# A change to a kernel

A Trainium2 kernel in raw Bass. Each change is traced through the code before it is run; then its result is given, and at the end why.

## The kernel

This version passes the check below.

~~~python
from contextlib import ExitStack
import concourse.bass as bass
from concourse import mybir
F32 = mybir.dt.float32
F32R = mybir.dt.float32r
ALU = mybir.AluOpType
ACT = mybir.ActivationFunctionType
AX = mybir.AxisListType
def metaformer_kernel(nc, x, w_d, w_u, w_r, w_l, router_w, router_b, expert_w, expert_b, out):
    B, C, H, W = x.shape
    TAPS = w_d.shape[-1]
    E = expert_w.shape[0]
    P = 2 * C
    HP, WP = H // 2, W // 2
    SH = TAPS // 2 + 1
    SHIFTS = [0, -1, 1, -2, 2]
    TAPE = TAPS + 1
    G = 2
    BG = B // G
    REG = B * W
    NV, NH = BG * WP, HP * BG
    CH = 4
    BC = B // CH
    NC = REG // CH
    TN = 128
    TILES = -(-REG // TN)
    TAIL = REG - (TILES - 1) * TN
    NG = TILES * 2
    BIG = 1.0e30
    ctx = ExitStack()
    with ctx:
        def sb(name, shape, dt=F32):
            return ctx.enter_context(nc.sbuf_tensor(name, shape, dt))
        def sem(name):
            return ctx.enter_context(nc.semaphore(name))
        act_buf = sb("act_buf", [P, HP * REG])
        rows = act_buf[:, :].rearrange("p (h b w) -> p h b w", h=H, b=B)
        cols = act_buf[:, :].rearrange("p (j b w) -> p j b w", j=HP, b=B)
        x_in = sb("x_in", [P, 2, B, W])
        parts = sb("parts", [P, 2 * 2 * REG], F32R)
        nwv = SH * P
        vw = parts[:, 0:4 * nwv].rearrange("p (k l s m) -> p k l s m", k=2, l=2, s=SH)
        NPAD = BG * (WP + 2)
        carry = parts[:, 4 * nwv:4 * nwv + 2 * G * NPAD].rearrange("p (l g b w) -> p l g b w", l=2, g=G, b=BG)
        tok = parts[:, :].rearrange("p (s q n) -> p s q n", s=2, q=2)
        NSM = NG * E
        scratch = sb("scratch", [P, 2 * E * P + 9 * NSM])
        raw_w = scratch[:, 0:4 * C * TAPS].rearrange("p (k n) -> p k n", k=4)
        tape = act_buf[:, (HP * REG - 4 * C * TAPE):].rearrange("p (k t c) -> p k t c", k=4, t=TAPE)
        new_row = scratch[:, 0:2 * 2 * G * NV].rearrange("p (a q g n) -> p a q g n", a=2, q=2, g=G)
        sm = scratch[:, 2 * E * P:].rearrange("p (k n e) -> p k n e", k=9, e=E)
        logit, hit, first, rest, second, gate1, gate2 = (sm[:, k] for k in range(7))
        gate = [sm[:, 7], sm[:, 8]]
        late = sb("late", [P, SH * 2 * P])
        hw = late[:, 0:2 * nwv].rearrange("p (k s m) -> p k s m", k=2, s=SH)
        more = sb("more", [P, E * P])
        gated = [scratch[:, 0:E * P], scratch[:, E * P:2 * E * P], late[:, 0:E * P], more[:, :]]
        gated = [g.rearrange("p (e m) -> p e m", e=E) for g in gated]
        early = act_buf[:, (HP - 8) * REG:(HP - 8) * REG + 3 * 4 * NC].rearrange("p (k b n) -> p k b n", k=3, b=4)
        kbuf = sb("kbuf", [P, G, HP, BG])
        sq = sb("sq", [P, 2, NC])
        lnv = sb("lnv", [P, 2, NC])
        rstd = sb("rstd", [P, 2, NC])
        xn = sb("xn", [P, 1, NC])
        ident = sb("ident", [P, P])
        mean_w = sb("mean_w", [P, P])
        center_w = sb("center_w", [P, P])
        eps_c = sb("eps_c", [P, 2])
        rank_w = sb("rank_w", [P, NG, E])
        ew = sb("ew", [P, E * C + E])
        eb = sb("eb", [P, E * C + E])
        em = sb("em", [P, 2, E * C], F32R)
        rm = sb("rm", [P, 2, E], F32R)
        best = sb("best", [P, 6, NG])
        banks = [ctx.enter_context(nc.psum_tensor(f"bank{i}", [P, 512], F32)) for i in range(8)]
        CONV = [0, 1]
        CEN, VAR = [2, 3], [4, 5]
        OUTS = [[0, 1], [2, 3]]
        TLN = [4, 5]
        LOG = TLN[0]
        SUM = [6, 7]
        ACT_TILES = (0, 2, 4, 6, 7, 8, 9, 11)
        LAG = 2
        SEQ = 2 * TILES
        def gates(engine, j, p, q):
            mine = [(a, b) for a in range(TILES) for b in range(2) if (a in ACT_TILES and b == 1) == (engine == "act")]
            return len(mine) * j + sum(m <= (p, q) for m in mine)
        def stage_of(k):
            k = k % SEQ
            return k % 4 if k < SEQ - 6 else (k - (SEQ - 6)) % 3
        def stage(slot, p):
            return gated[stage_of(TILES * slot + p)]
        def stage_age(slot, p):
            k = TILES * slot + p
            return next(d for d in range(1, SEQ) if stage_of(k - d) == stage_of(k))
        def later(n):
            return not isinstance(n, int) or n > 0
        s_wraw_v = sem("s_wraw_v")
        s_wraw_h = sem("s_wraw_h")
        s_eraw = sem("s_eraw")
        s_x = [sem("s_x0"), sem("s_x1")]
        s_id0 = sem("s_id0")
        s_id = sem("s_id")
        s_cst = sem("s_cst")
        s_tape0 = sem("s_tape0")
        s_tape = sem("s_tape")
        s_wt = sem("s_wt")
        s_wh = sem("s_wh")
        s_wv = sem("s_wv")
        s_cmean = sem("s_cmean")
        s_em = sem("s_em")
        s_d = sem("s_d")
        s_sq = sem("s_sq")
        s_v = sem("s_v")
        s_ln = sem("s_ln")
        s_r = sem("s_r")
        s_xn = sem("s_xn")
        s_h = [sem(f"s_h{g}") for g in range(G)]
        s_l = [sem(f"s_l{g}") for g in range(G)]
        s_mm = [sem(f"s_mm{g}") for g in range(G)]
        s_new = [sem(f"s_new{g}") for g in range(G)]
        s_trv = sem("s_trv")
        s_tra = sem("s_tra")
        s_k = [sem(f"s_k{g}") for g in range(G)]
        s_hm = [sem(f"s_hm{g}") for g in range(G)]
        s_cb = [sem(f"s_cb{g}") for g in range(G)]
        s_t = sem("s_t")
        s_d2 = sem("s_d2")
        s_sq2 = sem("s_sq2")
        s_v2 = sem("s_v2")
        s_ln2 = sem("s_ln2")
        s_r2 = sem("s_r2")
        s_xn2 = sem("s_xn2")
        s_th = sem("s_th")
        s_tl = sem("s_tl")
        s_lt = sem("s_lt")
        s_sm = sem("s_sm")
        s_ex = sem("s_ex")
        s_p = sem("s_p")
        s_g = sem("s_g")
        s_ga = sem("s_ga")
        s_ps = sem("s_ps")
        s_y = sem("s_y")
        s_o = sem("s_o")
        s_out = sem("s_out")
        block = ctx.enter_context(nc.Block())
        def pair_view(dram, j, q):
            return dram.rearrange("b c (j q) w -> q j c b w", q=2)[q, j]
        def load_conv(engine, k, w):
            for q in range(2):
                engine.dma_start(raw_w[q * C:(q + 1) * C, k], w.rearrange("o i a b -> o (i a b)")).then_inc(s_wraw_v if k < 2 else s_wraw_h, 16)
        @block.sync
        def _(sp):
            def load(j, slot):
                for q in range(2):
                    sp.dma_start(x_in[q * C:(q + 1) * C, slot], pair_view(x, j, q)).then_inc(s_x[slot], 16)
            load(0, 0)
            load(1, 1)
            load_conv(sp, 2, w_r)
            load_conv(sp, 3, w_l)
            for q in range(2):
                half = slice(q * C, (q + 1) * C)
                sp.dma_start(ew[half, 0:E * C].rearrange("p (e c) -> p e c", e=E),
                              expert_w.rearrange("e d c -> d e c")).then_inc(s_eraw, 16)
                sp.dma_start(ew[half, E * C:], router_w).then_inc(s_eraw, 16)
            sp.dma_start(eb[:, 0:E * C],
                          expert_b.rearrange("(o e) c -> o (e c)", o=1).broadcast_to([P, E * C])).then_inc(s_eraw, 16)
            sp.dma_start(eb[:, E * C:], router_b.rearrange("(o e) -> o e", o=1).broadcast_to([P, E])).then_inc(s_eraw, 16)
            with sp.Fori(1, HP // 2) as i:
                for slot in range(2):
                    sp.wait_ge(s_d, 2 * CH * i - CH + CH * slot)
                    load(2 * i + slot, slot)
            for slot in range(2):
                sp.wait_ge(s_d, CH * (HP - 1 + slot))
                load(slot, slot)
            def store(j):
                sp.wait_ge(s_o, 2 + TILES * (j + 1))
                for q in range(2):
                    sp.dma_start(pair_view(out, j, q), cols[q * C:(q + 1) * C, j]).then_inc(s_out, 16)
            def reload(j, slot):
                sp.wait_ge(s_t, CH * (j - 1))
                load(j, slot)
            reload(2, 0)
            with sp.Fori(0, HP // 2 - 2) as i:
                for slot in range(2):
                    reload(2 * i + slot + 3, 1 - slot)
                    store(2 * i + slot)
            reload(HP - 1, 1)
            for j in range(HP - 4, HP):
                store(j)
            sp.wait_ge(s_out, HP * 32)
        @block.gpsimd
        def _(pool):
            nc.gpsimd.memset(ident[:, :], 0.0).then_inc(s_id0, 1)
            pool.wait_ge(s_id0, 1)
            nc.gpsimd.affine_select(out=ident[:, :], in_=ident[:, :], compare_op=ALU.not_equal, fill=1.0,
                                    base=0, pattern=[[-1, P]], channel_multiplier=1).then_inc(s_id, 1)
            def residual(j, slot, c):
                t = cols[:, j, c * BC:(c + 1) * BC]
                nc.gpsimd.tensor_tensor(t, t, x_in[:, slot, c * BC:(c + 1) * BC], ALU.add).then_inc(s_t, 1)
            def pair_sums(j, slot, p):
                pool.wait_ge(s_g, gates("dve", j, p, 1))
                if p in ACT_TILES:
                    pool.wait_ge(s_ga, gates("act", j, p, 1))
                buf = stage(slot, p)
                nc.gpsimd.tensor_tensor(buf[:, 0:4], buf[:, 0:4], buf[:, 4:8], ALU.add).then_inc(s_ps, 1)
            def region(j, slot, ahead, visit):
                for p in range(TILES):
                    if ahead is not None and p in (6, 8, 10, 12):
                        if p == 6:
                            pool.wait_ge(s_x[slot], 32 * (HP // 2 + visit))
                        residual(ahead, slot, p // 2 - 3)
                    if j is not None:
                        pair_sums(j, slot, p)
            for g in range(G):
                pool.wait_ge(s_cb[g], 2 * W - 2)
            region(None, 0, 0, 1)
            region(None, 1, 1, 1)
            region(0, 0, 2, 2)
            with pool.Fori(1, HP // 2 - 1) as i:
                region(2 * i - 1, 1, 2 * i + 1, i + 1)
                region(2 * i, 0, 2 * i + 2, i + 2)
            region(HP - 3, 1, HP - 1, HP // 2)
            region(HP - 2, 0, None, None)
            region(HP - 1, 1, None, None)
        SMN = 19
        GAP_STEP = 12
        STEP_AT = [(7, 1), (7, 2), (8, 0), (8, 1), (8, 2), (9, 0), (9, 1), (9, 2), (10, 0), (10, 1), (10, 2),
                   (10, 2), (11, 0), (11, 1), (11, 1), (11, 2), (11, 2), (12, 0), (12, 1)]
        EXP_TILE = STEP_AT[GAP_STEP - 1][0] + 1
        NCST = 4 + E + 2 + 1
        @block.scalar
        def _(act):
            load_conv(act, 0, w_d)
            load_conv(act, 1, w_u)
            nc.scalar.preload_act_table_set("natural_log_exp_and_others")
            def square(n, b):
                act.wait_ge(s_d, n + 1)
                act.activation(sq[:, b], banks[CEN[b]][:, 0:NC], ACT.Square).then_inc(s_sq, 1)
            def inv_std(n, b):
                act.wait_ge(s_v, n + 1)
                act.wait_ge(s_xn, n + 1)
                act.activation(lnv[:, b], banks[VAR[b]][:, 0:NC], ACT.Ln, bias=eps_c[:, 0:1]).then_inc(s_ln, 1)
                act.wait_ge(s_ln, n + 1)
                act.activation(rstd[:, b], lnv[:, b], ACT.Exp, scale=-0.5).then_inc(s_r, 1)
            act.wait_ge(s_cst, NCST)
            for k in range(2 * CH + 2):
                if k < 2 * CH:
                    act.wait_ge(s_d, k + 1)
                    act.activation(early[:, 0, k % 4], banks[k % 4][:, 0:NC], ACT.Square).then_inc(s_sq, 1)
                if k >= 2:
                    act.wait_ge(s_v, k - 1)
                    if k >= 6:
                        act.wait_ge(s_xn, k - 3)
                    act.activation(early[:, 1, (k - 2) % 4], banks[4 + (k - 2) % 4][:, 0:NC], ACT.Ln,
                                   bias=eps_c[:, 0:1]).then_inc(s_ln, 1)
                    act.wait_ge(s_ln, k - 1)
                    act.activation(early[:, 2, (k - 2) % 4], early[:, 1, (k - 2) % 4], ACT.Exp,
                                   scale=-0.5).then_inc(s_r, 1)
            for n in range(8):
                k = n // 2
                act.wait_ge(s_wt, n + 1)
                lo, hi = (0, 4) if n % 2 == 0 else (4, SH)
                dst = vw[:, k, 0, lo:hi] if k < 2 else hw[:, k - 2, lo:hi]
                act.activation(dst, banks[n][:, 0:(hi - lo) * P].rearrange("p (s m) -> p s m", m=P),
                               ACT.Copy).then_inc(s_wh, 1)
            act.wait_ge(s_xn, 2 + 2 * CH)
            for g in range(G):
                act.activation(carry[:, 0, g, :, 1:WP + 1],
                               rows[:, 0, g * BG:(g + 1) * BG], ACT.Copy).then_inc(s_h[g], 1)
            def down_round(t, g):
                act.wait_ge(s_new[g], t)
                act.activation(carry[:, 0, g, :, 1:WP + 1],
                               rows[:, t, g * BG:(g + 1) * BG], ACT.Copy).then_inc(s_h[g], 1)
            def down_pair(i, norm):
                for m in range(CH):
                    if norm:
                        square(CH * (i + 2) + m, m % 2)
                    down_round(2 * i + 1 + m // G, m % G)
                    if norm:
                        inv_std(CH * (i + 2) + m, m % 2)
            with act.Fori(0, (HP - 2) // 2) as i:
                for u in range(2):
                    down_pair(2 * i + u, True)
            down_pair(HP - 2, False)
            for g in range(G):
                down_round(H - 1, g)
            def round_row(t, par, q):
                for g in range(G):
                    act.wait_ge(s_new[g], t)
                    act.activation(carry[:, 0, g, :, 1:WP + 1],
                                   new_row[:, par, q, g].rearrange("p (b w) -> p b w", b=BG), ACT.Copy).then_inc(s_h[g], 1)
            def move_cross(j, par):
                for g in range(G):
                    for q in range(2):
                        dst = cols[q * C:(q + 1) * C, j, g * BG:(g + 1) * BG].rearrange("p b (w a) -> p b w a", a=2)[:, :, :, 1 - q]
                        src = new_row[(1 - q) * C:(2 - q) * C, par, q, g].rearrange("p (b w) -> p b w", b=BG)
                        act.activation(dst, src, ACT.Copy).then_inc(s_tra, 1)
            round_row(H, 1, 0)
            act.wait_ge(s_trv, G)
            move_cross(HP - 1, 1)
            with act.Fori(0, (HP - 2) // 2) as i:
                for par in range(2):
                    t = 4 * i + 2 * par + H + 1
                    round_row(t, par, 1)
                    round_row(t + 1, par, 0)
                    move_cross(HP - 2 - par - 2 * i, par)
            round_row(2 * H - 3, 0, 1)
            for g in range(G):
                act.wait_ge(s_new[g], 2 * H - 2)
            move_cross(0, 0)
            def copy_back(u, w):
                for g in range(G):
                    act.wait_ge(s_k[g], u + 1)
                    act.activation(cols[:, :, g * BG:(g + 1) * BG, w], kbuf[:, g], ACT.Copy).then_inc(s_cb[g], 1)
            with act.Fori(1, W) as u:
                copy_back(u, u)
            with act.Fori(W, 2 * W - 2) as u:
                w = u * -1 + (2 * W - 2)
                copy_back(u, w)
            def norm_square(j, c):
                act.wait_ge(s_d2, CH * j + c + 1)
                act.activation(sq[:, c % 2], banks[TLN[c % 2]][:, 0:NC], ACT.Square).then_inc(s_sq2, 1)
            def norm_std(j, c):
                n = CH * j + c
                act.wait_ge(s_v2, n + 1)
                act.activation(lnv[:, c % 2], banks[TLN[1 - c % 2]][:, 0:NC], ACT.Ln, bias=eps_c[:, 1:2]).then_inc(s_ln2, 1)
                act.wait_ge(s_ln2, n + 1)
                act.activation(rstd[:, c % 2], lnv[:, c % 2], ACT.Exp, scale=-0.5).then_inc(s_r2, 1)
            def first_part(j, slot, c):
                act.wait_ge(s_xn2, CH * j + c + 1)
                if c == 0 and later(j - 1):
                    act.wait_ge(s_p, 2 * TILES * (j - 1))
                for q in range(2):
                    half = slice(q * C, (q + 1) * C)
                    act.activation(tok[half, slot, q, c * NC:(c + 1) * NC], xn[half, 0], ACT.Identity,
                                   bias=1.0).then_inc(s_th, 1)
            def exponential(j):
                act.wait_ge(s_sm, SMN * j + GAP_STEP)
                act.activation(best[:, 3], best[:, 2], ACT.Exp).then_inc(s_ex, 1)
            def gate_odd(j, slot, p):
                n = TILES * j + p
                act.wait_ge(s_sm, SMN * (j + 1))
                if later(n - stage_age(slot, p) + 1):
                    act.wait_ge(s_y, n - stage_age(slot, p) + 1)
                act.wait_ge(s_p, 2 * n + 2)
                for e in range(E):
                    last = act.activation(stage(slot, p)[:, e, C:P], banks[OUTS[(TILES * slot + p) % 2][1]][:, e * C:(e + 1) * C],
                                          ACT.Copy, scale=gate[slot][:, 2 * p + 1, e:e + 1])
                last.then_inc(s_ga, 1)
            def region(j, slot, now, ahead):
                for p in range(TILES):
                    if now is not None:
                        if p in (0, 2, 4):
                            first_part(now, 1 - slot, p // 2 + 1)
                        if p in (0, 2):
                            norm_square(now, p // 2 + 2)
                        if p in (1, 3):
                            norm_std(now, (p + 3) // 2)
                        if p == EXP_TILE:
                            exponential(now)
                    if ahead is not None:
                        if p == 9:
                            norm_square(ahead, 0)
                        if p == 10:
                            norm_std(ahead, 0)
                        if p == 11:
                            first_part(ahead, slot, 0)
                            norm_square(ahead, 1)
                        if p == 12:
                            norm_std(ahead, 1)
                    if j is not None and p in ACT_TILES:
                        gate_odd(j, slot, p)
            region(None, 0, None, 0)
            region(None, 1, 0, 1)
            region(0, 0, 1, 2)
            with act.Fori(1, HP // 2 - 1) as i:
                region(2 * i - 1, 1, 2 * i, 2 * i + 1)
                region(2 * i, 0, 2 * i + 1, 2 * i + 2)
            region(HP - 3, 1, HP - 2, HP - 1)
            region(HP - 2, 0, HP - 1, None)
            region(HP - 1, 1, None, None)
        @block.vector
        def _(dve):
            nc.vector.memset(best[:, :, :], 0.0).then_inc(s_xn, 2)
            for edge in (0, WP + 1):
                for k in range(2):
                    nc.vector.memset(carry[:, k, :, :, edge].bitcast(F32), 0.0).then_inc(s_tape0, 1)
            for q in range(2):
                nc.vector.memset(tape[q * C:(q + 1) * C, :, (1 - q) * TAPS], 0.0).then_inc(s_tape0, 1)
            nc.vector.memset(lnv[:, 0, 0:1], 0.0).then_inc(s_o, 2)
            nc.vector.memset(lnv[:, 0, 1:2], 0.0).then_inc(s_tra, 1)
            for g in range(G):
                nc.vector.memset(lnv[:, 1, g:g + 1], 0.0).then_inc(s_cb[g], 1)
            for q in range(2):
                for a in range(2):
                    nc.vector.memset(mean_w[q * C:(q + 1) * C, a * C:(a + 1) * C],
                                     1.0 / C if a == q else 0.0).then_inc(s_cst, 1)
            for e in range(E):
                nc.vector.memset(rank_w[:, :, e], float(E - e)).then_inc(s_cst, 1)
            nc.vector.memset(eps_c[:, 0:1], 1.0e-6).then_inc(s_cst, 1)
            nc.vector.memset(eps_c[:, 1:2], 1.0e-5).then_inc(s_cst, 1)
            dve.wait_ge(s_id, 1)
            dve.wait_ge(s_cst, 4)
            nc.vector.tensor_tensor(center_w[:, :], ident[:, :], mean_w[:, :], ALU.subtract).then_inc(s_cst, 1)
            dve.wait_ge(s_wraw_v, 4 * 16)
            dve.wait_ge(s_tape0, 6)
            def space_taps(k):
                for q in range(2):
                    nc.vector.tensor_copy(tape[q * C:(q + 1) * C, k, q:q + TAPS],
                                          raw_w[q * C:(q + 1) * C, k].rearrange("p (c t) -> p t c", t=TAPS)).then_inc(s_tape, 1)
            space_taps(0)
            space_taps(1)
            def normalise_rows(n, b, j, c, centred=None, inv=None):
                if centred is None:
                    centred, inv = banks[CEN[b]][:, 0:NC], rstd[:, b]
                dve.wait_ge(s_r, n + 1)
                for q in range(2):
                    for a in range(2):
                        half = slice(q * C, (q + 1) * C)
                        src = centred[half].rearrange("p (b w a) -> p b w a", b=BC, a=2)[:, :, :, a]
                        scl = inv[half].rearrange("p (b w a) -> p b w a", b=BC, a=2)[:, :, :, a]
                        last = nc.vector.tensor_tensor(rows[a * C:(a + 1) * C, 2 * j + q, c * BC:(c + 1) * BC],
                                                       src, scl, ALU.mult)
                last.then_inc(s_xn, 1)
            for k in range(2 * CH):
                normalise_rows(k, k % 4, k // CH, k % CH, banks[k % 4][:, 0:NC], early[:, 2, k % 4])
            dve.wait_ge(s_wraw_h, 4 * 16)
            space_taps(2)
            space_taps(3)
            for n in range(4):
                lo, hi = (0, 4) if n % 2 == 0 else (4, SH)
                dve.wait_ge(s_wh, n + 1)
                nc.vector.tensor_tensor(vw[:, n // 2, 1, lo:hi], banks[n][:, 0:(hi - lo) * P].rearrange("p (s m) -> p s m", m=P),
                                        vw[:, n // 2, 0, lo:hi].bitcast(F32), ALU.subtract).then_inc(s_wv, 1)
            for g in range(G):
                dve.wait_ge(s_h[g], 1)
                nc.vector.tensor_tensor(carry[:, 1, g, :, 1:WP + 1], rows[:, 0, g * BG:(g + 1) * BG],
                                        carry[:, 0, g, :, 1:WP + 1].bitcast(F32),
                                        ALU.subtract).then_inc(s_l[g], 1)
            dve.wait_ge(s_cmean, 1)
            dve.wait_ge(s_eraw, 6 * 16)
            nc.vector.tensor_tensor(ew[:, 0:E * C], ew[:, 0:E * C], banks[SUM[0]][:, 0:E * C], ALU.subtract).then_inc(s_em, 1)
            nc.vector.tensor_tensor(ew[:, E * C:], ew[:, E * C:], banks[SUM[1]][:, 0:E], ALU.subtract).then_inc(s_em, 1)
            dve.wait_ge(s_em, 2)
            nc.vector.scalar_tensor_tensor(ew[:, :], eb[:, :], 1.0 / C, ew[:, :], ALU.mult, ALU.add).then_inc(s_em, 1)
            dve.wait_ge(s_em, 3)
            nc.vector.tensor_copy(em[:, 0], ew[:, 0:E * C]).then_inc(s_em, 1)
            nc.vector.tensor_copy(rm[:, 0], ew[:, E * C:]).then_inc(s_em, 1)
            dve.wait_ge(s_em, 5)
            nc.vector.tensor_tensor(em[:, 1], ew[:, 0:E * C], em[:, 0].bitcast(F32), ALU.subtract).then_inc(s_em, 1)
            nc.vector.tensor_tensor(rm[:, 1], ew[:, E * C:], rm[:, 0].bitcast(F32), ALU.subtract).then_inc(s_em, 1)
            def down_step(t, g, between):
                row = rows[:, t, g * BG:(g + 1) * BG]
                conv = banks[CONV[g]][:, 0:NV].rearrange("p (b w) -> p b w", b=BG)
                dve.wait_ge(s_mm[g], t)
                nc.vector.scalar_tensor_tensor(row, conv, 0.0, row, ALU.max, ALU.add).then_inc(s_new[g], 1)
                between()
                dve.wait_ge(s_h[g], t + 1)
                nc.vector.tensor_tensor(carry[:, 1, g, :, 1:WP + 1], row,
                                        carry[:, 0, g, :, 1:WP + 1].bitcast(F32), ALU.subtract).then_inc(s_l[g], 1)
            def down_pair(i, before, norm):
                for m in range(CH):
                    def between():
                        if m == 0 and before:
                            normalise_rows(CH * (i + 1) + CH - 1, 1, i + 1, CH - 1)
                        if m > 0 and norm:
                            normalise_rows(CH * (i + 2) + m - 1, (m - 1) % 2, i + 2, m - 1)
                    down_step(2 * i + 1 + m // G, m % G, between)
            down_pair(0, False, True)
            down_pair(1, True, True)
            with dve.Fori(1, (HP - 2) // 2) as i:
                for u in range(2):
                    down_pair(2 * i + u, True, True)
            down_pair(HP - 2, True, False)
            for g in range(G):
                down_step(H - 1, g, lambda: None)
            def up_step(t, h, par, q):
                for g in range(G):
                    row = rows[:, h, g * BG:(g + 1) * BG].rearrange("p b w -> p (b w)")
                    dve.wait_ge(s_mm[g], t)
                    nc.vector.scalar_tensor_tensor(new_row[:, par, q, g], banks[CONV[g]][:, 0:NV], 0.0, row,
                                                   ALU.max, ALU.add).then_inc(s_new[g], 1)
                    dve.wait_ge(s_h[g], t + 1)
                    nc.vector.tensor_tensor(carry[:, 1, g, :, 1:WP + 1],
                                            new_row[:, par, q, g].rearrange("p (b w) -> p b w", b=BG),
                                            carry[:, 0, g, :, 1:WP + 1].bitcast(F32), ALU.subtract).then_inc(s_l[g], 1)
            def move_same(j, par):
                for g in range(G):
                    for q in range(2):
                        half = slice(q * C, (q + 1) * C)
                        dst = cols[half, j, g * BG:(g + 1) * BG].rearrange("p b (w a) -> p b w a", a=2)[:, :, :, q]
                        src = new_row[half, par, q, g].rearrange("p (b w) -> p b w", b=BG)
                        nc.vector.tensor_copy(dst, src).then_inc(s_trv, 1)
            PM = 2 * G
            for g in range(G):
                nc.vector.tensor_copy(new_row[:, 1, 1, g].rearrange("p (b w) -> p b w", b=BG),
                                      rows[:, H - 1, g * BG:(g + 1) * BG]).then_inc(s_trv, 1)
            up_step(H, H - 2, 1, 0)
            dve.wait_ge(s_trv, G)
            move_same(HP - 1, 1)
            with dve.Fori(0, (HP - 2) // 2) as i:
                h_odd = [i * -4 + (H - 3 - 2 * par) for par in range(2)]
                h_even = [i * -4 + (H - 4 - 2 * par) for par in range(2)]
                for par in range(2):
                    t = 4 * i + 2 * par + H + 1
                    if par == 1:
                        dve.wait_ge(s_tra, PM * (2 * i + 1) + 1)
                    else:
                        dve.wait_ge(s_tra, PM * 2 * i + 1)
                    up_step(t, h_odd[par], par, 1)
                    up_step(t + 1, h_even[par], par, 0)
                    move_same(HP - 2 - par - 2 * i, par)
            dve.wait_ge(s_tra, PM * (HP - 2) + 1)
            up_step(2 * H - 3, 1, 0, 1)
            for g in range(G):
                nc.vector.tensor_copy(new_row[:, 0, 0, g].rearrange("p (b w) -> p b w", b=BG),
                                      rows[:, 0, g * BG:(g + 1) * BG]).then_inc(s_new[g], 1)
            for g in range(G):
                dve.wait_ge(s_new[g], 2 * H - 2)
            move_same(0, 0)
            dve.wait_ge(s_tra, PM * HP + 1)
            dve.wait_ge(s_trv, G + PM * HP)
            for g in range(G):
                nc.vector.tensor_copy(kbuf[:, g], cols[:, :, g * BG:(g + 1) * BG, 0]).then_inc(s_k[g], 1)
            def col_step(u, w):
                for g in range(G):
                    dve.wait_ge(s_hm[g], u)
                    dve.wait_ge(s_cb[g], u)
                    nc.vector.scalar_tensor_tensor(kbuf[:, g], banks[CONV[g]][:, 0:NH].rearrange("p (j b) -> p j b", j=HP), 0.0,
                                                   cols[:, :, g * BG:(g + 1) * BG, w], ALU.max, ALU.add).then_inc(s_k[g], 1)
            with dve.Fori(1, W) as u:
                col_step(u, u)
            with dve.Fori(W, 2 * W - 2) as u:
                w = u * -1 + (2 * W - 2)
                col_step(u, w)
            def flat(j):
                return cols[:, j].rearrange("p b w -> p (b w)")
            def normalise(j, c):
                n = CH * j + c
                dve.wait_ge(s_r2, n + 1)
                if later(n):
                    dve.wait_ge(s_tl, 2 * n)
                nc.vector.tensor_tensor(xn[:, 0], banks[TLN[c % 2]][:, 0:NC], rstd[:, c % 2], ALU.mult).then_inc(s_xn2, 1)
            def second_part(j, slot, c):
                dve.wait_ge(s_th, 2 * (CH * j + c + 1))
                span = slice(c * NC, (c + 1) * NC)
                for q in range(2):
                    half, other = slice(q * C, (q + 1) * C), slice((1 - q) * C, (2 - q) * C)
                    nc.vector.scalar_tensor_tensor(tok[other, slot, q, span], xn[half, 0], 1.0,
                                                   tok[half, slot, q, span].bitcast(F32),
                                                   ALU.add, ALU.subtract).then_inc(s_tl, 1)
            def spread(v):
                return v.unsqueeze(2).to_broadcast([P, NG, E])
            m1, m2, gap, ex, den, idx = (best[:, k] for k in range(6))
            def softmax_steps(j, slot):
                v = nc.vector
                return [
                    lambda: v.tensor_reduce(logit, banks[LOG][:, 0:2 * NSM].rearrange("p (n l e) -> p n e l", l=2, e=E), AX.X, ALU.add),
                    lambda: v.tensor_reduce(m1, logit, AX.X, ALU.max),
                    lambda: v.tensor_tensor(hit, logit, spread(m1), ALU.is_equal),
                    lambda: v.tensor_tensor(hit, hit, rank_w[:, :, :], ALU.mult),
                    lambda: v.tensor_reduce(idx, hit, AX.X, ALU.max),
                    lambda: v.tensor_tensor(first, rank_w[:, :, :], spread(idx), ALU.is_equal),
                    lambda: v.scalar_tensor_tensor(rest, first, -BIG, logit, ALU.mult, ALU.add),
                    lambda: v.tensor_reduce(m2, rest, AX.X, ALU.max),
                    lambda: v.tensor_tensor(hit, rest, spread(m2), ALU.is_equal),
                    lambda: v.tensor_tensor(hit, hit, rank_w[:, :, :], ALU.mult),
                    lambda: v.tensor_reduce(idx, hit, AX.X, ALU.max),
                    lambda: v.tensor_tensor(gap, m2, m1, ALU.subtract),
                    lambda: v.tensor_tensor(second, rank_w[:, :, :], spread(idx), ALU.is_equal),
                    lambda: v.tensor_scalar(den, ex, 1.0, None, ALU.add),
                    lambda: v.reciprocal(m1, den),
                    lambda: v.tensor_tensor(m2, ex, m1, ALU.mult),
                    lambda: v.tensor_tensor(gate1, first, spread(m1), ALU.mult),
                    lambda: v.tensor_tensor(gate2, second, spread(m2), ALU.mult),
                    lambda: v.tensor_tensor(gate[slot], gate1, gate2, ALU.add),
                ]
            def softmax(j, slot, at):
                steps = softmax_steps(j, slot)
                for k in range(SMN):
                    if STEP_AT[k] == at:
                        if k == 0:
                            dve.wait_ge(s_lt, j + 1)
                        elif k == GAP_STEP + 1:
                            dve.wait_ge(s_ex, j + 1)
                        if k > 0:
                            dve.wait_ge(s_sm, SMN * j + k)
                        steps[k]().then_inc(s_sm, 1)
            def gate_half(j, slot, p, q):
                n = TILES * j + p
                if q == 0:
                    if p == 0:
                        dve.wait_ge(s_sm, SMN * (j + 1))
                    if later(n - stage_age(slot, p) + 1):
                        dve.wait_ge(s_y, n - stage_age(slot, p) + 1)
                dve.wait_ge(s_p, 2 * n + q + 1)
                src = banks[OUTS[(TILES * slot + p) % 2][q]][:, 0:E * C].rearrange("p (e c) -> p e c", e=E)
                scl = gate[slot][:, 2 * p + q].unsqueeze(2).to_broadcast([P, E, C])
                nc.vector.tensor_tensor(stage(slot, p)[:, :, q * C:(q + 1) * C], src, scl, ALU.mult).then_inc(s_g, 1)
            def add_out(j, slot, p):
                n, par = TILES * j + p, (TILES * slot + p) % 2
                width, off = (TN, 0) if p < TILES - 1 else (TAIL, TN - TAIL)
                dst = flat(j)[:, p * TN:p * TN + width]
                dve.wait_ge(s_y, n + 1)
                nc.vector.tensor_tensor(dst, banks[SUM[par]][:, off:off + width], dst, ALU.add).then_inc(s_o, 1)
            def add_behind(j, slot, p):
                if p >= LAG:
                    add_out(j, slot, p - LAG)
                elif later(j):
                    add_out(j - 1, 1 - slot, TILES + p - LAG)
            def region(j, slot, now, ahead):
                for p in range(TILES):
                    if now is not None and p in (0, 2, 4):
                        normalise(now, p // 2 + 1)
                    if ahead is not None and p == 11:
                        normalise(ahead, 0)
                    for part in range(3):
                        if j is not None:
                            if part == 2:
                                add_behind(j, slot, p)
                            elif part == 0 or p not in ACT_TILES:
                                gate_half(j, slot, p, part)
                        if now is not None:
                            softmax(now, 1 - slot, (p, part))
                    if now is not None and p in (0, 2, 4):
                        second_part(now, 1 - slot, p // 2 + 1)
                    if ahead is not None and p == 11:
                        second_part(ahead, slot, 0)
            region(None, 0, None, 0)
            region(None, 1, 0, 1)
            region(0, 0, 1, 2)
            with dve.Fori(1, HP // 2 - 1) as i:
                region(2 * i - 1, 1, 2 * i, 2 * i + 1)
                region(2 * i, 0, 2 * i + 1, 2 * i + 2)
            region(HP - 3, 1, HP - 2, HP - 1)
            region(HP - 2, 0, HP - 1, None)
            region(HP - 1, 1, None, None)
            for p in range(TILES - LAG, TILES):
                add_out(HP - 1, 1, p)
        @block.tensor
        def _(pe):
            mm = nc.tensor.matmul
            def center(n, b, slot, c):
                pe.wait_ge(s_xn, n + 1)
                mm(banks[CEN[b]][:, 0:NC], center_w[:, :],
                   x_in[:, slot, c * BC:(c + 1) * BC].rearrange("p b w -> p (b w)"),
                   start=True, stop=True).then_inc(s_d, 1)
            def variance(n, b):
                pe.wait_ge(s_sq, n + 1)
                mm(banks[VAR[b]][:, 0:NC], mean_w[:, :], sq[:, b], start=True, stop=True).then_inc(s_v, 1)
            pe.wait_ge(s_id, 1)
            pe.wait_ge(s_cst, NCST)
            for k in range(2 * CH + 1):
                if k < 2 * CH:
                    if k % CH == 0:
                        pe.wait_ge(s_x[k // CH], 32)
                    if k >= 4:
                        pe.wait_ge(s_xn, k - 1)
                    c = k % CH
                    mm(banks[k % 4][:, 0:NC], center_w[:, :],
                       x_in[:, k // CH, c * BC:(c + 1) * BC].rearrange("p b w -> p (b w)"),
                       start=True, stop=True).then_inc(s_d, 1)
                if k >= 1:
                    pe.wait_ge(s_sq, k)
                    mm(banks[4 + (k - 1) % 4][:, 0:NC], mean_w[:, :], early[:, 0, (k - 1) % 4],
                       start=True, stop=True).then_inc(s_v, 1)
            pe.wait_ge(s_xn, 2 + 2 * CH)
            for n in range(8):
                k = n // 2
                shifts = list(enumerate(SHIFTS))[0:4] if n % 2 == 0 else list(enumerate(SHIFTS))[4:SH]
                pe.wait_ge(s_tape, 2 * k + 2)
                for si, s in shifts:
                    t = 2 * s + TAPS // 2
                    taps = tape[:, k, t:t + 2].rearrange("p a c -> p (a c)")
                    last = nc.tensor.transpose(banks[n][:, (si % 4) * P:(si % 4 + 1) * P], taps, ident[:, :])
                last.then_inc(s_wt, 1)
            pe.wait_ge(s_eraw, 6 * 16)
            pe.wait_ge(s_wh, 8)
            pe.wait_ge(s_wv, 4)
            mm(banks[SUM[0]][:, 0:E * C], mean_w[:, :], ew[:, 0:E * C], start=True, stop=True)
            mm(banks[SUM[1]][:, 0:E], mean_w[:, :], ew[:, E * C:], start=True, stop=True).then_inc(s_cmean, 1)
            def row_step(t, k, g, middle=lambda: None):
                acc = banks[CONV[g]][:, 0:NV].rearrange("p (b w) -> p b w", b=BG)
                def taps(wpart, cpart, first, final):
                    for si, s in enumerate(SHIFTS):
                        lo, hi = (max(0, -s), min(WP, WP - s)) if abs(s) != 1 else (0, WP)
                        last = mm(acc[:, :, lo:hi], vw[:, k, wpart, si], carry[:, cpart, g, :, lo + s + 1:hi + s + 1],
                                  start=first and si == 0, stop=final and si == SH - 1)
                    return last
                pe.wait_ge(s_h[g], t)
                taps(0, 0, True, False)
                taps(1, 0, False, False)
                middle()
                pe.wait_ge(s_l[g], t)
                taps(0, 1, False, True).then_inc(s_mm[g], 1)
            def down_pair(i, slot, visit):
                for m in range(CH):
                    n = CH * (i + 2) + m
                    def middle():
                        if m == 0:
                            pe.wait_ge(s_x[slot], 32 * visit)
                        center(n, m % 2, slot, m)
                    row_step(2 * i + 1 + m // G, 0, m % G, middle)
                    variance(n, m % 2)
            with pe.Fori(0, (HP - 2) // 2) as i:
                for u in range(2):
                    down_pair(2 * i + u, u, i + 2)
            for t in range(H - 3, H):
                for g in range(G):
                    row_step(t, 0, g)
            with pe.Fori(H, 2 * H - 2) as t:
                for g in range(G):
                    row_step(t, 1, g)
            def col_step(u, k):
                for g in range(G):
                    pe.wait_ge(s_k[g], u)
                    for si, s in enumerate(SHIFTS):
                        lo, hi = max(0, -s), min(HP, HP - s)
                        last = mm(banks[CONV[g]][:, lo * BG:hi * BG], hw[:, k, si],
                                  kbuf[:, g, lo + s:hi + s].rearrange("p j b -> p (j b)"),
                                  start=si == 0, stop=si == SH - 1)
                    last.then_inc(s_hm[g], 1)
            with pe.Fori(1, W) as u:
                col_step(u, 0)
            with pe.Fori(W, 2 * W - 2) as u:
                col_step(u, 1)
            def center_tokens(j, c):
                n = CH * j + c
                pe.wait_ge(s_t, n + 1)
                if c > 0:
                    pe.wait_ge(s_ln2, n)
                elif later(j):
                    pe.wait_ge(s_sm, SMN * (j - 1) + 1)
                mm(banks[TLN[c % 2]][:, 0:NC], center_w[:, :],
                   cols[:, j, c * BC:(c + 1) * BC].rearrange("p b w -> p (b w)"),
                   start=True, stop=True).then_inc(s_d2, 1)
            def variance_tokens(j, c):
                n = CH * j + c
                pe.wait_ge(s_sq2, n + 1)
                if later(n):
                    pe.wait_ge(s_xn2, n)
                mm(banks[TLN[1 - c % 2]][:, 0:NC], mean_w[:, :], sq[:, c % 2], start=True, stop=True).then_inc(s_v2, 1)
            def tile_lo(p):
                return min(p * TN, REG - TN)
            def logits(j, slot, c):
                pe.wait_ge(s_tl, 2 * (CH * j + c + 1))
                if c == 0:
                    pe.wait_ge(s_ln2, CH * (j + 1))
                for p in range(TILES):
                    if c * NC < tile_lo(p) + TN <= (c + 1) * NC:
                        for q in range(2):
                            k = 2 * E * (2 * p + q)
                            last = mm(banks[LOG][:, k:k + 2 * E], tok[:, slot, q, tile_lo(p):tile_lo(p) + TN],
                                      rm[:, :, :].rearrange("p l e -> p (l e)"), start=True, stop=True)
                if c == CH - 1:
                    last.then_inc(s_lt, 1)
            def experts(j, slot, p):
                n, span = TILES * j + p, slice(tile_lo(p), tile_lo(p) + TN)
                for q in range(2):
                    sem_g, engine = (s_ga, "act") if q == 1 and (p - 2) % TILES in ACT_TILES else (s_g, "dve")
                    if p >= 2:
                        pe.wait_ge(sem_g, gates(engine, j, p - 2, q))
                    elif later(j):
                        pe.wait_ge(sem_g, gates(engine, j - 1, p - 2 + TILES, q))
                    for b in range(2):
                        last = mm(banks[OUTS[(TILES * slot + p) % 2][q]][:, 0:E * C], tok[:, slot, q, span], em[:, b],
                                  start=b == 0, stop=b == 1)
                    last.then_inc(s_p, 1)
            def sum_experts(j, slot, p):
                n = TILES * j + p
                pe.wait_ge(s_ps, n + 1)
                pe.wait_ge(s_o, n + 1)
                for e in range(E // 2):
                    last = mm(banks[SUM[(TILES * slot + p) % 2]][:, 0:TN], stage(slot, p)[:, e], ident[:, :],
                              start=e == 0, stop=e == E // 2 - 1, is_transpose=True)
                last.then_inc(s_y, 1)
            def region(j, slot, now, ahead):
                for p in range(TILES):
                    if j is not None:
                        experts(j, slot, p)
                    if now is not None:
                        if p in (1, 3):
                            variance_tokens(now, (p + 3) // 2)
                        if p in (0, 2):
                            center_tokens(now, p // 2 + 2)
                        if p in (5, 6):
                            for c in ((0, 1), (2, 3))[p - 5]:
                                logits(now, 1 - slot, c)
                    if ahead is not None:
                        if p == 9:
                            center_tokens(ahead, 0)
                        if p in (10, 12):
                            variance_tokens(ahead, p // 2 - 5)
                        if p == 11:
                            center_tokens(ahead, 1)
                    if j is not None:
                        if p >= LAG:
                            sum_experts(j, slot, p - LAG)
                        elif later(j):
                            sum_experts(j - 1, 1 - slot, TILES + p - LAG)
            pe.wait_ge(s_em, 7)
            region(None, 0, None, 0)
            region(None, 1, 0, 1)
            region(0, 0, 1, 2)
            with pe.Fori(1, HP // 2 - 1) as i:
                region(2 * i - 1, 1, 2 * i, 2 * i + 1)
                region(2 * i, 0, 2 * i + 1, 2 * i + 2)
            region(HP - 3, 1, HP - 2, HP - 1)
            region(HP - 2, 0, HP - 1, None)
            region(HP - 1, 1, None, None)
            for p in range(TILES - LAG, TILES):
                sum_experts(HP - 1, 1, p)
_INS = ['x', 'L0_conv_w_d', 'L0_conv_w_u', 'L0_conv_w_r', 'L0_conv_w_l',
        'L0_ffn_router_w', 'L0_ffn_router_b', 'L0_ffn_expert_w', 'L0_ffn_expert_b']
def kernel(**inputs):
    import numpy as np
    import concourse.bacc as bacc
    from concourse.bass_utils import run_bass_kernel_spmd
    nc = bacc.Bacc("TRN2", target_bir_lowering=False, num_devices=1)
    arrays, args = {}, []
    for name in _INS:
        a = np.ascontiguousarray(inputs[name])
        arrays[name] = a
        args.append(nc.dram_tensor(name, a.shape, mybir.dt.from_np(a.dtype), kind="ExternalInput").ap())
    shape = arrays['x'].shape
    args.append(nc.dram_tensor("result", shape, F32, kind="ExternalOutput").ap())
    metaformer_kernel(nc, *args)
    r = run_bass_kernel_spmd(nc, [arrays], core_ids=[0])
    return r.results[0]["result"]
~~~

## The check

Each version is built for the chip and then run in the instruction-level simulator with its race detector on. The run must end, and the outputs must be finite and agree with the reference within bounds. A version can fail by a data race, a semaphore race, a deadlock, NaN or inf, wrong values, a read of memory that it has not written, or a refusal by the build. The simulator fills memory that was never written with NaN and refuses most reads of bytes that still belong to an earlier tile. The race detector takes semaphore waits and drains, with what follows from them, as order. Queue order serves between TensorE's matmuls and transposes, except in the row-tile case below; on another engine it does not order a compute instruction's write after an earlier compute instruction's read, whatever the distance. It also counts as data races, when nothing orders them, two engines on one PSUM bank and 32-partition quadrant, reads included; two matmuls from different row tiles of one tiling mode into one bank and quadrant; and two Pool instructions in which different Q7 cores both read or both write the same 16 partitions, the cores being counted from each operand's start partition. A wait on an engine's compute instruction covers its earlier compute instructions. Most reads of SBUF or PSUM bytes last written under another tensor's name are refused, padding included.

## Change 1, to the kernel above

~~~diff
--- before.py
+++ after.py
@@ -79,12 +79,17 @@
         TLN = [4, 5]
         LOG = TLN[0]
         SUM = [6, 7]
-        ACT_TILES = (0, 2, 4, 6, 7, 8, 9, 11)
+        ACT_TILES = (5, 6, 7, 8, 9, 10)
         LAG = 2
         SEQ = 2 * TILES
         def gates(engine, j, p, q):
             mine = [(a, b) for a in range(TILES) for b in range(2) if (a in ACT_TILES and b == 1) == (engine == "act")]
             return len(mine) * j + sum(m <= (p, q) for m in mine)
+        def second_part(engine, slot, c, q):
+            half, other = slice(q * C, (q + 1) * C), slice((1 - q) * C, (2 - q) * C)
+            span = slice(c * NC, (c + 1) * NC)
+            return engine.scalar_tensor_tensor(tok[other, slot, q, span], xn[half, 0], 1.0,
+                                               tok[half, slot, q, span].bitcast(F32), ALU.add, ALU.subtract)
         def stage_of(k):
             k = k % SEQ
             return k % 4 if k < SEQ - 6 else (k - (SEQ - 6)) % 3
@@ -133,6 +138,7 @@
         s_xn2 = sem("s_xn2")
         s_th = sem("s_th")
         s_tl = sem("s_tl")
+        s_tp = sem("s_tp")
         s_lt = sem("s_lt")
         s_sm = sem("s_sm")
         s_ex = sem("s_ex")
@@ -204,7 +210,7 @@
                     pool.wait_ge(s_ga, gates("act", j, p, 1))
                 buf = stage(slot, p)
                 nc.gpsimd.tensor_tensor(buf[:, 0:4], buf[:, 0:4], buf[:, 4:8], ALU.add).then_inc(s_ps, 1)
-            def region(j, slot, ahead, visit):
+            def region(j, slot, now, ahead, visit):
                 for p in range(TILES):
                     if ahead is not None and p in (6, 8, 10, 12):
                         if p == 6:
@@ -212,21 +218,28 @@
                         residual(ahead, slot, p // 2 - 3)
                     if j is not None:
                         pair_sums(j, slot, p)
+                    if now is not None and p in (0, 2, 4):
+                        pool.wait_ge(s_th, 2 * (CH * now + p // 2 + 2))
+                        second_part(nc.gpsimd, 1 - slot, p // 2 + 1, 1).then_inc(s_tp, 1)
+                    if ahead is not None and p == 11:
+                        pool.wait_ge(s_th, 2 * (CH * ahead + 1))
+                        second_part(nc.gpsimd, slot, 0, 1).then_inc(s_tp, 1)
             for g in range(G):
                 pool.wait_ge(s_cb[g], 2 * W - 2)
-            region(None, 0, 0, 1)
-            region(None, 1, 1, 1)
-            region(0, 0, 2, 2)
+            region(None, 0, None, 0, 1)
+            region(None, 1, 0, 1, 1)
+            region(0, 0, 1, 2, 2)
             with pool.Fori(1, HP // 2 - 1) as i:
-                region(2 * i - 1, 1, 2 * i + 1, i + 1)
-                region(2 * i, 0, 2 * i + 2, i + 2)
-            region(HP - 3, 1, HP - 1, HP // 2)
-            region(HP - 2, 0, None, None)
-            region(HP - 1, 1, None, None)
+                region(2 * i - 1, 1, 2 * i, 2 * i + 1, i + 1)
+                region(2 * i, 0, 2 * i + 1, 2 * i + 2, i + 2)
+            region(HP - 3, 1, HP - 2, HP - 1, HP // 2)
+            region(HP - 2, 0, HP - 1, None, None)
+            region(HP - 1, 1, None, None, None)
         SMN = 19
         GAP_STEP = 12
         STEP_AT = [(7, 1), (7, 2), (8, 0), (8, 1), (8, 2), (9, 0), (9, 1), (9, 2), (10, 0), (10, 1), (10, 2),
                    (10, 2), (11, 0), (11, 1), (11, 1), (11, 2), (11, 2), (12, 0), (12, 1)]
+        LOGITS_AT = (4, 5, 5, 6)
         EXP_TILE = STEP_AT[GAP_STEP - 1][0] + 1
         NCST = 4 + E + 2 + 1
         @block.scalar
@@ -540,16 +553,9 @@
                 n = CH * j + c
                 dve.wait_ge(s_r2, n + 1)
                 if later(n):
-                    dve.wait_ge(s_tl, 2 * n)
+                    dve.wait_ge(s_tl, n)
+                    dve.wait_ge(s_tp, n)
                 nc.vector.tensor_tensor(xn[:, 0], banks[TLN[c % 2]][:, 0:NC], rstd[:, c % 2], ALU.mult).then_inc(s_xn2, 1)
-            def second_part(j, slot, c):
-                dve.wait_ge(s_th, 2 * (CH * j + c + 1))
-                span = slice(c * NC, (c + 1) * NC)
-                for q in range(2):
-                    half, other = slice(q * C, (q + 1) * C), slice((1 - q) * C, (2 - q) * C)
-                    nc.vector.scalar_tensor_tensor(tok[other, slot, q, span], xn[half, 0], 1.0,
-                                                   tok[half, slot, q, span].bitcast(F32),
-                                                   ALU.add, ALU.subtract).then_inc(s_tl, 1)
             def spread(v):
                 return v.unsqueeze(2).to_broadcast([P, NG, E])
             m1, m2, gap, ex, den, idx = (best[:, k] for k in range(6))
@@ -624,9 +630,11 @@
                         if now is not None:
                             softmax(now, 1 - slot, (p, part))
                     if now is not None and p in (0, 2, 4):
-                        second_part(now, 1 - slot, p // 2 + 1)
+                        dve.wait_ge(s_th, 2 * (CH * now + p // 2 + 2))
+                        second_part(nc.vector, 1 - slot, p // 2 + 1, 0).then_inc(s_tl, 1)
                     if ahead is not None and p == 11:
-                        second_part(ahead, slot, 0)
+                        dve.wait_ge(s_th, 2 * (CH * ahead + 1))
+                        second_part(nc.vector, slot, 0, 0).then_inc(s_tl, 1)
             region(None, 0, None, 0)
             region(None, 1, 0, 1)
             region(0, 0, 1, 2)
@@ -744,7 +752,8 @@
             def tile_lo(p):
                 return min(p * TN, REG - TN)
             def logits(j, slot, c):
-                pe.wait_ge(s_tl, 2 * (CH * j + c + 1))
+                pe.wait_ge(s_tl, CH * j + c + 1)
+                pe.wait_ge(s_tp, CH * j + c + 1)
                 if c == 0:
                     pe.wait_ge(s_ln2, CH * (j + 1))
                 for p in range(TILES):
@@ -784,8 +793,8 @@
                             variance_tokens(now, (p + 3) // 2)
                         if p in (0, 2):
                             center_tokens(now, p // 2 + 2)
-                        if p in (5, 6):
-                            for c in ((0, 1), (2, 3))[p - 5]:
+                        for c in range(CH):
+                            if p == LOGITS_AT[c]:
                                 logits(now, 1 - slot, c)
                     if ahead is not None:
                         if p == 9:
~~~

### Trace

1. The diff, in order.
- `ACT_TILES` becomes (5, 6, 7, 8, 9, 10). It drives `gates`, `gate_odd`, `gate_half`, `pair_sums` and the waits of `experts`.
- `second_part` becomes a shared helper taking an engine and a single `q`. It reads `xn` and `tok`, and writes `tok`.
- Semaphore `s_tp` is new.
- Pool's `region` gains `now` and issues `second_part(nc.gpsimd, ..., 1)` at p = 0, 2, 4 for `now` and at p = 11 for `ahead`. All its calls are renumbered.
- `LOGITS_AT = (4, 5, 5, 6)` is new.
- `normalise` on DVE waits `s_tl >= n` and `s_tp >= n`. The old two-half `second_part` goes, with its `s_th` wait.
- DVE's `region` now waits `s_th` and issues only q = 0.
- `logits` waits both semaphores at `CH*j + c + 1`, and the PE loop places it by `LOGITS_AT`.

2. Sizes. P = 2C, and the uses of p up to 12 fit TILES = 13. `STEP_AT` ends at (12, 1), so the loop needs 13 tiles. The `input` shapes are not printed; P = 128 and C = 64 follow from the 128-wide transposes and the tile arithmetic. H, W and B cancel out of what follows.

3. `ACT_TILES`. Can any counter disagree? ACT now has 6 odd halves per region and DVE 13 + 7 = 20. `gate_odd` runs for p in the tuple and increments `s_ga` once. `gate_half` skips part 1 for exactly those p and increments `s_g` otherwise. `gates("dve", 0, 4, 1)` = 10 and `gates("dve", 0, 5, 1)` = 11, with `gates("act", 0, 5, 1)` = 1. `experts` at p = 7 waits for tile 5: q = 1 goes to `s_ga >= 1`. At p = 0 of region 1, tile 11 q = 1 is DVE's: (11 - 0) tiles in, count 18 of 20. `pair_sums` calls the same function. The counters agree.

4. `s_tl` and `s_tp` counts. Each chunk now adds one to each, so after n chunks both read n. `normalise(j, c)` waits for n, so both halves' readers of `xn` are done before it is overwritten. `logits` for chunk c waits CH*j + c + 1 on both. Only DVE increments `s_tl` and only Pool `s_tp`, so no threshold can be met by a different engine's increment.

5. `LOGITS_AT`. Can logits at p = 4 hit bank 4 while another engine uses it? Bank 4 is `TLN[0]` and `LOG`. Chunk 3's variance goes to `TLN[1 - 1]`, bank 4, at PE p = 3, and its `Ln` reads it. The line `pe.wait_ge(s_ln2, CH * (j + 1))` in `logits` for c = 0 covers that read. Chunk 2's centred values in bank 4 are read by `normalise`, and `variance_tokens(j, 3)` already waited `s_xn2 >= n`. Chunk 3's centred values stay in bank 5. That closes it.

6. Can the new Pool waits make a cycle? At p = 0 Pool does `pair_sums(0)`, needing DVE's gate of tile 0, then waits `s_th` for chunk 1. ACT's `first_part` for chunk 1 needs `normalise(now, 1)`, issued by DVE at p = 0 ahead of its gate, and that needs `s_tp` for chunk 0, given by Pool at p = 11 of the previous region. DVE p = 2 needs Pool's chunk 1, behind `pair_sums(0)` only. DVE p = 4 needs Pool's chunk 2, behind `pair_sums(2)`, whose gates DVE has issued. PE p = 6 needs chunk 3, behind `pair_sums(4)`. Each wait points back to an earlier tile, so there is no cycle.

7. Tok hazards. Pool writes `tok[0:64, slot, 1, span]` and reads `tok[64:128, slot, 1, span]`, which ACT wrote. `pool.wait_ge(s_th, 2 * (...))` covers both halves of that chunk. ACT's earlier wait on `s_p` for slot reuse carries over to Pool through `s_th`. For chunk 0 of j = 0 the first wait is `s_th >= 2`, given by two `first_part` activations. The bytes are ordered across engines.

8. Pool against itself. The new instruction has q = 1, so `half` is partitions 64 to 127 and `other` is 0 to 63. Inputs `xn[half, 0]` and `tok[half, ...]` start at partition 64, the output at 0. Cores are counted from each operand's start partition, so core 0 reads 64–79, core 1 reads 80–95, and so on to core 3. Its neighbours, `residual` and `pair_sums`, use all 128 partitions from 0, so there core 4 reads 64–79. Different cores therefore read the same 16 partitions. The Trainium skill's GPSIMD page says successive Pool instructions are no barrier between the cores: each core starts the next one when its own share is done. The check counts such a pair unless something orders it.

9. Does a wait order the first such pair? In `region(None, 0, None, 0, 1)`, Pool issues `residual` c = 0, 1, 2 at p = 6, 8, 10, then at p = 11 waits `s_th >= 2` and issues `second_part`. The chain behind `s_th >= 2` is `first_part(0, 0, 0)`, `s_xn2 >= 1`, `normalise(0, 0)`, `s_r2 >= 1`, and back to `center_tokens(0, 0)`, whose wait is `s_t >= 1`. That covers only residual c = 0. `center_tokens(0, 1)`, waiting `s_t >= 2`, comes after chunk 0's variance on PE and nothing in chunk 0's chain needs it. Pool waits on `s_t` nowhere. So residual c = 1 and c = 2 may still be running: core 4 reads `cols` and `x_in` at 64–79 while core 0 reads `xn` there.

10. Later trips. In a steady region `pair_sums(0)` precedes chunk 1's `second_part`; the `s_th` chain returns to `normalise`, `s_tp` and `s_t`, not to this `s_ps`. The `residual` at p = 12 follows the p = 11 `second_part` with no wait on `s_tp` at all. The pair stays unordered on every trip.

11. Operand legality. The new instruction touches only SBUF, so Pool's lack of a PSUM port does not matter. Both inputs start at 64; the Trainium skill does not say that the output must share that start.

12. Weighing. Counters, bank 4, `tok` and the wait graph hold up. The deciding fault is in steps 8 to 10: half-range Pool operands starting at partition 64 beside full-range ones, with no completion wait between. It arises in the first Pool region, before any output. The forecast is a data race; the remaining doubt is whether the detector treats reads of different bytes in the same partitions as a conflict, and the check's wording says it does.

Verdict before the run: it fails with a data race (chance of passing: 12 in 100).

### Result

The version was refused by the build.

~~~text
ValueError: I-239: Engine Pool is invalid for TensorScalarPtr instruction. Must be DVE. A scalar_tensor_tensor runs only on the Vector engine (DVE), and the compiler refuses the program. Use nc.vector.scalar_tensor_tensor
  line 198, in metaformer_kernel: @block.gpsimd
  line 229, in _: region(None, 0, None, 0, 1)
  line 226, in region: second_part(nc.gpsimd, slot, 0, 1).then_inc(s_tp, 1)
  line 91, in second_part: return engine.scalar_tensor_tensor(tok[other, slot, q, span], xn[half, 0], 1.0,
~~~

## Trying a fix

The build refuses a `TensorScalarPtr` instruction on Pool: the shared `second_part` calls `engine.scalar_tensor_tensor`, and change 1 passes it `nc.gpsimd` at p = 11 of the first region. The three-chunk call at p = 0, 2, 4 has the same slip. Pool can form (xn + 1) − tok from plain `tensor_tensor`. The sum can use the 1.0 in `rank_w[:, 0, E - 1]` and the idle `kbuf`, quiet after Pool's `s_cb` waits, so no new space is taken. The cross-core reads of steps 8 to 10 would surface next. A full-range sum whose completion Pool awaits fences all earlier Pool work; awaiting `s_tp` fences the following work. This keeps the q = 1 halves on Pool.

~~~diff
--- before.py
+++ after.py
@@ -140,4 +140,5 @@
         s_tl = sem("s_tl")
         s_tp = sem("s_tp")
+        s_tq = sem("s_tq")
         s_lt = sem("s_lt")
         s_sm = sem("s_sm")
@@ -211,4 +212,15 @@
                 buf = stage(slot, p)
                 nc.gpsimd.tensor_tensor(buf[:, 0:4], buf[:, 0:4], buf[:, 4:8], ALU.add).then_inc(s_ps, 1)
+            plus = kbuf[:, :, :, :].rearrange("p g j b -> p (g j b)")[:, 0:NC]
+            one = rank_w[:, 0, E - 1:E].to_broadcast([P, NC])
+            def second_half(j, slot, c):
+                n = CH * j + c
+                span = slice(c * NC, (c + 1) * NC)
+                pool.wait_ge(s_th, 2 * (n + 1))
+                nc.gpsimd.tensor_tensor(plus, xn[:, 0], one, ALU.add).then_inc(s_tq, 1)
+                pool.wait_ge(s_tq, n + 1)
+                nc.gpsimd.tensor_tensor(tok[0:C, slot, 1, span], plus[C:P],
+                                        tok[C:P, slot, 1, span].bitcast(F32), ALU.subtract).then_inc(s_tp, 1)
+                pool.wait_ge(s_tp, n + 1)
             def region(j, slot, now, ahead, visit):
                 for p in range(TILES):
@@ -220,9 +232,7 @@
                         pair_sums(j, slot, p)
                     if now is not None and p in (0, 2, 4):
-                        pool.wait_ge(s_th, 2 * (CH * now + p // 2 + 2))
-                        second_part(nc.gpsimd, 1 - slot, p // 2 + 1, 1).then_inc(s_tp, 1)
+                        second_half(now, 1 - slot, p // 2 + 1)
                     if ahead is not None and p == 11:
-                        pool.wait_ge(s_th, 2 * (CH * ahead + 1))
-                        second_part(nc.gpsimd, slot, 0, 1).then_inc(s_tp, 1)
+                        second_half(ahead, slot, 0)
             for g in range(G):
                 pool.wait_ge(s_cb[g], 2 * W - 2)
~~~

Pool now issues only `tensor_tensor` here, with the fp32 sum rounded before the subtraction. The `s_tq` wait covers earlier Pool work, and the `s_tp` wait holds back later work, so differing cores and the reuse of `kbuf` are ordered. `s_tp` still rises once per chunk. The risks are the 64-to-0 partition shift on Pool and the unprinted shapes: `kbuf` must hold `NC` columns, which holds for W up to 2H. A pass is likely. Chance of passing: 77 in 100.

The patched version was refused by the build.

~~~text
IndexError: slice (Some(0), Some(400), None) for dimension 1 is out of range [0, 288] for [128, 288]
  line 847, in kernel: metaformer_kernel(nc, *args)
  line 199, in metaformer_kernel: @block.gpsimd
  line 214, in _: plus = kbuf[:, :, :, :].rearrange("p g j b -> p (g j b)")[:, 0:NC]
~~~

### A second try, on top of the first

The first refusal no longer appears: the build now stops at the `plus` line of the first patch, which fell short on space. Dimension 1 of `kbuf`, flattened, has 288 columns, that is G*HP*BG = HP*B; the slice asks for 400, which is `NC`, so REG is 1600. The assumption that W is at most 2H was wrong. The sum needs another idle fp32 buffer of 128 partitions and 400 columns. `eb` has E*C + E columns, 520 with E = 8 and C = 64. Its only reader is the `scalar_tensor_tensor` that forms `ew`. That read precedes DVE's column steps, whose `s_k` increments lead through ACT to the `s_cb` counts that Pool awaits before its first region. Using it adds no allocation.

~~~diff
--- before.py
+++ after.py
@@ -212,5 +212,5 @@
                 buf = stage(slot, p)
                 nc.gpsimd.tensor_tensor(buf[:, 0:4], buf[:, 0:4], buf[:, 4:8], ALU.add).then_inc(s_ps, 1)
-            plus = kbuf[:, :, :, :].rearrange("p g j b -> p (g j b)")[:, 0:NC]
+            plus = eb[:, 0:NC]
             one = rank_w[:, 0, E - 1:E].to_broadcast([P, NC])
             def second_half(j, slot, c):
~~~

The slice of 400 now lies within the 520 columns of `eb`, and the fill and the sole read of `eb` are ordered before Pool's first sum through `s_eraw`, `s_k` and `s_cb`. The waits on `s_tq` and `s_tp` still order its reuse and the differing cores. What remains untested is the build's view of Pool inputs at partition 64 with an output at 0, and of the broadcast column. A pass is likely. Chance of passing: 79 in 100.

The patched version passed the check.

The pass shows that the build accepts Pool's `tensor_tensor` from partition 64 to 0 and that 400 columns of `eb` serve; it was not run on a chip. The patch cures the refusal and keeps the q = 1 halves on Pool. Each chunk there now takes two Pool instructions, each awaited. The first try's `kbuf` rested on unprinted shapes. No run tested the `s_tq` and `s_tp` waits alone.

## Why change 1 failed

The build decides by opcode and engine: the rule comes from its message, and no order of events can satisfy it. Before the change these lines were safe because DVE issued both halves through `nc.vector`. The second refusal rests on another build rule: a slice must lie within its tensor's columns, whatever idle time that tensor has.

On a chip. The build refuses this version, so no program exists and nothing reaches a chip.

The trace in hindsight. Step 11 was incomplete: "The new instruction touches only SBUF, so Pool's lack of a PSUM port does not matter." That sentence is true, but the step checked only the memory and start partitions, and assumed that Pool can issue the opcode. The printed code gave a warning, though no proof: every `scalar_tensor_tensor` in the first kernel is `nc.vector`, while Pool's arithmetic is only `nc.gpsimd.tensor_tensor`. The builder's rule itself had to be known.

Steps 8 to 10 traced a second fault, two Pool instructions whose cores differ on one set of partitions. No run showed it, since the build stopped first. Its reasoning follows the check's rule. The patched version still has half-range operands beside full-range ones, and puts completion waits on both sides of them. Step 12 forecast this race, although a refusal by the build comes before any race.

Step 2's claim that H, W and B "cancel out of what follows" is unsupported: `logits` picks tiles by `NC`, which depends on B and W. Step 6's closing line, "Each wait points back to an earlier tile", is too strong: at p = 0 Pool waits for DVE's gate of tile 0 and for ACT's `first_part` at that same p. The absence of a cycle rests on the order inside the tile. The counts in steps 3 to 5 recount correctly.

To carry over. When a change moves an instruction to another engine, check first that this engine can issue that opcode, before any ordering; here `scalar_tensor_tensor` is accepted only on the Vector engine.
